# A change to a kernel

A Trainium2 kernel in raw Bass. Each change is traced through the code before it is run; then its result is given, and at the end why.

## The inputs

The reference program's inputs, by name, type and shape:

~~~text
L0_attn_x: float32 [8, 512, 128]
L0_attn_Wq: float32 [128, 128]
L0_attn_bq: float32 [128]
L0_attn_Wk: float32 [128, 128]
L0_attn_bk: float32 [128]
L0_attn_Wv: float32 [128, 128]
L0_attn_bv: float32 [128]
L0_attn_gamma: float32 [128]
L0_attn_beta: float32 [128]
L0_ffn_ln_scale: float32 [128]
L0_ffn_ln_bias: float32 [128]
L0_ffn_attn_w: float32 [128, 128]
L0_ffn_attn_b: float32 [128]
L0_ffn_gate_w: float32 [8, 128]
L0_ffn_w1: float32 [8, 128, 512]
L0_ffn_b1: float32 [8, 512]
L0_ffn_w2: float32 [8, 512, 128]
L0_ffn_b2: float32 [8, 128]
L0_ffn_next_w: float32 [128, 128]
L0_ffn_next_b: float32 [128]
~~~

## The kernel

This version passes the check below. Parts that the changes do not touch are left out, as marked.

~~~python
from contextlib import ExitStack
import concourse.bass as bass
from concourse import mybir
F32 = mybir.dt.float32
BF16 = mybir.dt.bfloat16
I32 = mybir.dt.int32
ALU = mybir.AluOpType
ACT = mybir.ActivationFunctionType
AX = mybir.AxisListType
P = 128
B, T, C = 8, 512, 128
HEADS, DH = 16, 8
E, HID = 8, 512
MB = 2
NT = B * T // P
TB = T // P
STEPS = B // MB
MT = NT // MB
GROUPS = ((0, 2 * TB), (2 * TB, NT - 2 * TB))
EC = T // 2
HC = HID // P
G = 4
NG = HEADS // G
PARTS = 3
VW = DH + 1
SPLIT = PARTS * PARTS * DH
MROW = SPLIT
BIG = 2.0 ** 100
SCALE = float(DH) ** -0.5
RSQRT_SEED = 0x5F3759DF
TOP12 = -4096
class Tokens:
    def __init__(self, eng):
        self.eng, self.counts = eng, {}
    def next(self, sem, n=1):
        key = id(sem)
        count = self.counts.get(key, (sem, 0))[1] + n
        self.counts[key] = (sem, count)
        return count
    def settle(self):
        for sem, count in self.counts.values():
            self.eng.sem_inc(sem, -count)
        self.counts = {}
def rsqrt_newton(link, dve, y, t, a, steps):
# ... lines 45 to 61 left out
def build(nc, x, wq, wk, wv, wattn, wnext, w1, w2, cols, rows, out):
    with ExitStack() as ctx:
        build_program(nc, ctx, x, wq, wk, wv, wattn, wnext, w1, w2, cols, rows, out)
def build_program(nc, ctx, x, wq, wk, wv, wattn, wnext, w1, w2, cols, rows, out):
    def sb(name, shape, dt=F32, where=ctx):
        return where.enter_context(nc.sbuf_tensor(name, shape, dt))
    def sem(name):
        return ctx.enter_context(nc.semaphore(name))
    x_tiles = x.rearrange("b (n p) c -> p (b n) c", p=P)
    out_tiles = out.rearrange("b (n p) c -> p (b n) c", p=P)
    parts_dram = nc.dram_tensor("parts_scratch", (B, 2, PARTS, DH, HEADS, T), BF16, kind="Internal").ap()
    mask_dram = nc.dram_tensor("mask_scratch", (NT, P), BF16, kind="Internal").ap()
    x_all = sb("x_all", [P, NT, C])
    xn_all = sb("xn_all", [P, NT, C])
    gate_all = sb("gate_all", [P, NT, C])
    v_all = sb("v_all", [P, NT, HEADS * VW])
    zero_all = sb("zero_all", [P, NT])
    live_all = sb("live_all", [P, NT])
    ones_b = sb("ones_b", [PARTS, T], BF16)
    ident = sb("ident", [P, P])
    ident_b = sb("ident_b", [P, P], BF16)
    causal = sb("causal", [P, P], BF16)
    causalT = sb("causalT", [P, P], BF16)
    rows_sb = sb("rows_sb", [P, 4, C])
    banks = ctx.enter_context(nc.psum_tensor("banks", [P, 8, 512], F32))
    with ExitStack() as one:
        def s1(name, shape, dt=F32):
            return sb(name, shape, dt, one)
        wq_sb, wk_sb, wv_sb = s1("wq_sb", [P, C]), s1("wk_sb", [P, C]), s1("wv_sb", [P, C])
        wattn_sb, wnext_sb = s1("wattn_sb", [P, C]), s1("wnext_sb", [P, C])
        w1_sb = s1("w1_sb", [P, E, HID])
        w2_sb = s1("w2_sb", [P, E, HC, C])
        cols_sb = s1("cols_sb", [P, cols.shape[1]])
        bq, bk, ln_scale, ln_bias, attn_b = (cols_sb[:, k:k + 1] for k in range(5))
        b2 = [cols_sb[:, 5 + e:6 + e] for e in range(E)]
        b1 = [[cols_sb[:, 5 + E + HC * e + j:6 + E + HC * e + j] for j in range(HC)] for e in range(E)]
# ... lines 98 to 100 left out
        bias_rows = s1("bias_rows", [P, 2, C], BF16)
        s16, s8, s4 = s1("s16", [P, NT, 16]), s1("s8", [P, NT, 2, 4]), s1("s4", [P, NT, 4])
        s2 = s1("s2", [P, NT, 2])
        win = s1("win", [P, NT, 4])
        small = s1("small", [P, 16, NT])
        cen = s1("cen", [P, NT, C])
        work = s1("work", [P, NT, C])
        quo = s1("quo", [P, TB, C])
        qhi = s1("qhi", [P, TB, C])
        qlo = s1("qlo", [P, TB, C])
        xn_st = s1("xn_st", [P, STEPS, TB, C])
        xl_st = s1("xl_st", [P, STEPS, TB, C])
        norm2 = s1("norm2", [P, STEPS, 2, TB])
        xnT = s1("xnT", [P, 2, T])
        xlT = s1("xlT", [P, T])
        xaP = s1("xaP", [P, T])
        xaT = s1("xaT", [P, T])
        hid = s1("hid", [P, 2, HC, EC])
        eoT = s1("eoT", [P, T])
        full = s1("full", [P, 2, T])
        rest = s1("rest", [P, 2, T])
        parts = s1("parts", [P, 2, PARTS, T], BF16)
        gel = s1("gel", [P, T])
        tah = s1("tah", [P, T])
        mask_b = s1("mask_b", [P, NT], BF16)
        maskT = s1("maskT", [NT, P], BF16)
        TRX, TRL, QB, KB, VB, XB, H0B = range(7)
        x_in = [sem(f"x_in{k}") for k in range(len(GROUPS))]
        rows_in, bias_ready = sem("rows_in"), sem("bias_ready")
        var_ready, pool_self = sem("var_ready"), sem("pool_self")
        w_in, w_ffn_in = sem("w_in"), sem("w_ffn_in")
        blank, consts = sem("blank"), sem("consts")
        dve_self, act_self = sem("dve_self"), sem("act_self")
        xn_ready, sums_ready = sem("xn_ready"), sem("sums_ready")
        xl_ready, xn_kept = sem("xl_ready"), [sem(f"xn_kept{n}") for n in range(STEPS)]
        keep_ready = sem("keep_ready")
        norm_free = sem("norm_free")
        trx_done, trl_done = sem("trx_done"), sem("trl_done")
        q_done, k_done, v_done = sem("q_done"), sem("k_done"), sem("v_done")
        xa_done, h_done, eo_done, next_done = sem("xa_done"), sem("h_done"), sem("eo_done"), sem("next_done")
        xnT_ready, xlT_ready = sem("xnT_ready"), sem("xlT_ready")
        split_ready, mid_ready = sem("split_ready"), sem("mid_ready")
        xaP_ready, hid_ready, eoT_ready = sem("xaP_ready"), sem("hid_ready"), sem("eoT_ready")
        tah_ready, vb_free = sem("tah_ready"), sem("vb_free")
        rest_ready, low_ready = sem("rest_ready"), sem("low_ready")
        xaT_ready, gate_done = sem("xaT_ready"), sem("gate_done")
        parts_out = [sem("q_parts_out"), sem("k_parts_out")]
        mask_ready, maskT_done, maskT_ready, mask_out = (sem(n) for n in (
            "mask_ready", "maskT_done", "maskT_ready", "mask_out"))
        mean, var, a, y, t, s, sh, sl, r, nr, rem, v2, y2 = (small[:, k, :] for k in range(13))
        def variances(link, eng, group):
            t0, n = group
            at = slice(t0, t0 + n)
            xg, tt = x_all[:, at, :], eng.tensor_tensor
            row_sum(link, tt, mean[:, at], s16[:, at, :], s8[:, at, :, :], s4[:, at, :], s2[:, at, :], xg)
# ... lines 156 to 166 left out
        with nc.Block() as block:
            @block.sync
            def _(sp):
                for k, (t0, n) in enumerate(GROUPS):
                    sp.dma_start(x_all[:, t0:t0 + n, :], x_tiles[:, t0:t0 + n, :]).then_inc(x_in[k], 16)
                    if k == 0:
                        sp.dma_start(rows_sb[:, :, :],
                                     rows.unsqueeze(0).broadcast_to([P, 4, C])).then_inc(rows_in, 16)
                    if k == 1:
                        for dst, src in ((wq_sb, wq), (wk_sb, wk), (wattn_sb, wattn), (wv_sb, wv), (wnext_sb, wnext)):
                            sp.dma_start(dst[:, :], src).then_inc(w_in, 16)
                        sp.dma_start(cols_sb[:, :], cols).then_inc(w_in, 16)
                sp.dma_start(w1_sb[:, :, :], w1.rearrange("e d h -> d e h")).then_inc(w_ffn_in, 16)
                sp.dma_start(w2_sb[:, :, :, :].rearrange("p e j d -> p (e j) d"),
                             w2.rearrange("e (j p) d -> p (e j) d", p=P)).then_inc(w_ffn_in, 16)
                with sp.Fori(0, MB) as m:
                    tok = Tokens(sp)
                    for n in range(STEPS):
                        sp.wait_ge(keep_ready, tok.next(keep_ready))
                        sp.dma_start(xn_all[:, bass.ds(m * MT + TB * n, TB), :], xn_st[:, n]).then_inc(xn_kept[n], 16)
                        for o in range(2):
                            sp.wait_ge(low_ready, tok.next(low_ready))
                            for k in range(PARTS):
                                dst = parts_dram[bass.ds(m * STEPS + n, 1), o, k].rearrange("b d h t -> (b h) d t")
                                sp.dma_start(dst, parts[:, o, k, :]).then_inc(parts_out[o], 16)
                    tok.settle()
                sp.wait_ge(maskT_ready, 1)
                sp.dma_start(mask_dram, maskT[:, :]).then_inc(mask_out, 16)
                sp.wait_ge(mask_out, 16)
            @block.gpsimd
            def _(pool):
                pool.memset(ident[:, :], 0.0).then_inc(blank, 1)
                pool.memset(ident_b[:, :], 0.0).then_inc(blank, 1)
                pool.memset(causal[:, :], 0.0).then_inc(blank, 1)
                pool.memset(causalT[:, :], 0.0).then_inc(blank, 1)
# ... lines 202 to 204 left out
                pool.wait_ge(blank, 7)
                for t in (ident, ident_b):
                    pool.affine_select(out=t[:, :], in_=t[:, :], compare_op=ALU.not_equal, fill=1.0, base=0,
                                       pattern=[[-1, P]], channel_multiplier=1).then_inc(blank, 1)
# ... lines 209 to 213 left out
                pool.wait_ge(blank, 12)
                pool.sem_inc(consts, 2)
                pool.sem_inc(gate_done, 1)
                chain = [0]
                def link(ins):
                    chain[0] += 1
                    ins.then_inc(pool_self, 1)
                    pool.wait_ge(pool_self, chain[0])
# ... lines 222 to 227 left out
                for p in range(PARTS):
                    on_p = slice(32 * p, 32 * p + 1)
                    link(pool.tensor_copy(bias_rows[on_p, :, :], bias_part[on_p, p]))
                pool.sem_inc(bias_ready, 1)
                pool.wait_ge(x_in[1], 16)
                variances(link, pool, GROUPS[1])
                pool.sem_inc(var_ready, 1)
                def rows3(t):
                    return t[:, :].rearrange("p (n c) -> p n c", c=C)
                def attended_rows(tok, n):
                    pool.wait_ge(xaP_ready, tok.next(xaP_ready))
                    pool.tensor_tensor(xaT[:, :], xaP[:, :], xnT[:, n % 2, :], ALU.add).then_inc(xaT_ready, 1)
                def gate(tok, m, n):
                    pool.wait_ge(tah_ready, tok.next(tah_ready))
                    pool.tensor_tensor(tah[:, :], tah[:, :], gel[:, :], ALU.mult).then_inc(blank, 1)
                    pool.wait_ge(blank, 1)
                    pool.sem_inc(blank, -1)
                    pool.tensor_tensor(gate_all[:, bass.ds(m * (STEPS * TB) + n * TB, TB), :],
                                       rows3(tah), rows3(gel), ALU.add).then_inc(gate_done, 1)
                pool.sem_inc(blank, -12)
                with pool.Fori(0, MB) as m:
                    tok = Tokens(pool)
                    for n in range(STEPS):
                        if n > 0:
                            attended_rows(tok, n)
                        for o in range(2):
                            pool.wait_ge(split_ready, tok.next(split_ready))
                            pool.tensor_tensor(rest[:, o, :], full[:, o, :], parts[:, o, 0, :],
                                               ALU.subtract).then_inc(rest_ready, 1)
                        if n == 0:
                            attended_rows(tok, n)
                        else:
                            gate(tok, m, n - 1)
                        for o in range(2):
                            pool.wait_ge(mid_ready, tok.next(mid_ready))
                            pool.tensor_tensor(parts[:, o, 2, :], rest[:, o, :], parts[:, o, 1, :],
                                               ALU.subtract).then_inc(low_ready, 1)
                    gate(tok, m, STEPS - 1)
                    tok.settle()
            @block.vector
            def _(dve):
                chain = [0]
                def link(ins):
                    chain[0] += 1
                    ins.then_inc(dve_self, 1)
                    dve.wait_ge(dve_self, chain[0])
                tt = dve.tensor_tensor
                def roots(group):
                    at = slice(group[0], group[0] + group[1])
                    a_, y_, t_, s_, sh_, sl_, r_, nr_, rem_ = (v[:, at] for v in (a, y, t, s, sh, sl, r, nr, rem))
                    rsqrt_newton(link, dve, y_, t_, a_, 3)
                    link(tt(s_, a_, y_, ALU.mult))
                    link(dve.tensor_scalar(sh_.bitcast(I32), s_.bitcast(I32), TOP12, None, ALU.bitwise_and))
                    link(tt(sl_, s_, sh_, ALU.subtract))
                    link(tt(t_, sh_, sh_, ALU.mult))
                    link(tt(rem_, a_, t_, ALU.subtract))
                    link(tt(t_, sh_, sl_, ALU.mult))
                    link(dve.scalar_tensor_tensor(out=rem_, in0=t_, scalar=-2.0, in1=rem_, op0=ALU.mult, op1=ALU.add))
                    link(tt(t_, sl_, sl_, ALU.mult))
                    link(tt(rem_, rem_, t_, ALU.subtract))
                    link(tt(t_, rem_, y_, ALU.mult))
                    link(dve.scalar_tensor_tensor(out=s_, in0=t_, scalar=0.5, in1=s_, op0=ALU.mult, op1=ALU.add))
                    link(dve.tensor_scalar(sh_.bitcast(I32), s_.bitcast(I32), TOP12, None, ALU.bitwise_and))
                    link(tt(sl_, s_, sh_, ALU.subtract))
                    link(dve.reciprocal(r_, s_))
                    link(dve.tensor_scalar(nr_, r_, -1.0, None, ALU.mult))
                def quotients(m, n):
                    tiles = slice(m * MT + TB * n, m * MT + TB * n + TB)
                    cu, wu = cen[:, tiles, :], work[:, tiles, :]
                    link(tt(quo[:, :, :], cu, r[:, tiles].unsqueeze(2).broadcast_to([P, TB, C]), ALU.mult))
                    link(dve.tensor_scalar(qhi[:, :, :].bitcast(I32), quo[:, :, :].bitcast(I32), TOP12, None, ALU.bitwise_and))
                    link(tt(qlo[:, :, :], quo[:, :, :], qhi[:, :, :], ALU.subtract))
                    if m > 0:
                        dve.wait_ge(norm_free, n + 1)
                        dve.wait_ge(xn_kept[n], 16)
                    for in0, by, in1, op, dst in (
                            (qhi, sh, cu, ALU.subtract, wu), (qlo, sh, wu, ALU.add, wu),
                            (qhi, sl, wu, ALU.add, wu), (qlo, sl, wu, ALU.add, wu),
                            (wu, nr, quo, ALU.add, xn_st[:, n])):
                        for k in range(TB):
                            at = m * MT + TB * n + k
                            ins = dve.scalar_tensor_tensor(out=dst[:, k, :], in0=in0[:, k, :], scalar=by[:, at:at + 1],
                                                           in1=in1[:, k, :], op0=ALU.mult, op1=op)
                        link(ins)
                    dve.sem_inc(xn_ready, 1)
                    dve.sem_inc(keep_ready, 1)
                def second_roots(group):
                    at = slice(group[0], group[0] + group[1])
                    link(dve.tensor_scalar(v2[:, at], var[:, at], 1.0 / C, None, ALU.mult))
                    link(tt(v2[:, at], v2[:, at], r[:, at], ALU.mult))
                    link(tt(v2[:, at], v2[:, at], r[:, at], ALU.mult))
                    link(dve.tensor_scalar(v2[:, at], v2[:, at], 1e-5, None, ALU.add))
                    rsqrt_newton(link, dve, y2[:, at], t[:, at], v2[:, at], 3)
                def sums(m, n):
                    tiles = slice(m * MT + TB * n, m * MT + TB * n + TB)
                    row_sum(link, tt, rem[:, tiles], s16[:, tiles, :], s8[:, tiles, :, :], s4[:, tiles, :],
                            s2[:, tiles, :], xn_st[:, n])
                    link(dve.scalar_tensor_tensor(out=norm2[:, n, 1], in0=rem[:, tiles], scalar=-1.0 / C,
                                                  in1=y2[:, tiles], op0=ALU.mult, op1=ALU.mult))
                    link(dve.tensor_copy(norm2[:, n, 0], y2[:, tiles]))
                    dve.sem_inc(sums_ready, 1)
                    link(dve.tensor_scalar(zero_all[:, tiles], rem[:, tiles], 0.0, None, ALU.is_equal))
                dve.wait_ge(x_in[0], 16)
                variances(link, dve, GROUPS[0])
                roots(GROUPS[0])
                quotients(0, 0)
                second_roots(GROUPS[0])
                sums(0, 0)
                quotients(0, 1)
                sums(0, 1)
                dve.wait_ge(var_ready, 1)
                roots(GROUPS[1])
                quotients(0, 2)
                second_roots(GROUPS[1])
                sums(0, 2)
                quotients(0, 3)
                sums(0, 3)
                for n in range(STEPS):
                    quotients(1, n)
                    sums(1, n)
                link(dve.tensor_scalar(live_all[:, :], zero_all[:, :], -1.0, 1.0, ALU.mult, ALU.add))
                dve.tensor_scalar(mask_b[:, :], zero_all[:, :], -BIG, None, ALU.mult).then_inc(mask_ready, 1)
            @block.scalar
            def _(act):
                act.wait_ge(w_in, 16 * 6)
                act.wait_ge(consts, 1)
                act.sem_inc(vb_free, 1)
                act.sem_inc(parts_out[0], 16 * PARTS)
                act.sem_inc(parts_out[1], 16 * PARTS)
                with act.Fori(0, MB) as m:
                    tok = Tokens(act)
                    def second_norm(n):
                        act.wait_ge(sums_ready, tok.next(sums_ready))
                        for k in range(TB):
                            ins = act.activation(xl_st[:, n, k, :], xn_st[:, n, k, :], ACT.Identity,
                                                 bias=norm2[:, n, 1, k:k + 1], scale=norm2[:, n, 0, k:k + 1])
                        ins.then_inc(xl_ready, 1)
                    def norm_out(n):
                        act.wait_ge(trx_done, tok.next(trx_done))
                        act.activation(xnT[:, n % 2, :], banks[:, TRX, :], ACT.Copy).then_inc(xnT_ready, 1)
                    def second_out():
                        act.wait_ge(trl_done, tok.next(trl_done))
                        act.activation(xlT[:, :], banks[:, TRL, :], ACT.Identity, bias=ln_bias,
                                       scale=ln_scale).then_inc(xlT_ready, 1)
                    def product_out():
                        act.wait_ge(xa_done, tok.next(xa_done))
                        act.activation(xaP[:, :], banks[:, XB, :], ACT.Identity, bias=attn_b).then_inc(xaP_ready, 1)
                    def gelu_out(n):
                        act.wait_ge(next_done, tok.next(next_done))
                        act.wait_ge(gate_done, tok.next(gate_done))
                        act.activation(gel[:, :], banks[:, VB, :], ACT.Gelu).then_inc(act_self, 1)
                        act.wait_ge(act_self, tok.next(act_self))
                        act.sem_inc(vb_free, 1)
                        if n + 1 < STEPS:
                            product_out()
                        act.activation(tah[:, :], gel[:, :], ACT.Tanh, scale=0.5).then_inc(tah_ready, 1)
                    norm_out(0)
                    for n in range(STEPS):
                        for o, bias, done in ((0, bq, q_done), (1, bk, k_done)):
                            act.wait_ge(done, tok.next(done))
                            act.wait_ge(parts_out[o], tok.next(parts_out[o], 16 * PARTS))
                            act.activation(full[:, o, :], banks[:, QB + o, :], ACT.Relu, bias=bias)
                            act.activation(parts[:, o, 0, :], banks[:, QB + o, :], ACT.Relu,
                                           bias=bias).then_inc(split_ready, 1)
                        act.wait_ge(v_done, tok.next(v_done))
                        at = bass.ds(m * (STEPS * TB) + n * TB, TB)
                        act.activation(v_all[:, at, :].rearrange("p n (h w) -> p n h w", w=VW)[:, :, :, 0:DH],
                                       banks[:, VB, :].rearrange("p (n h d) -> p n h d", n=TB, d=DH),
                                       ACT.Relu).then_inc(vb_free, 1)
                        if n == 0:
                            second_norm(0)
                            second_out()
                            product_out()
                        for h in range(2):
                            bank = H0B if h == 0 else QB
                            for j in range(HC):
                                if j % 2 == 0:
                                    act.wait_ge(h_done, tok.next(h_done))
                                ins = act.activation(hid[:, h, j, :],
                                                     banks[:, bank + j // 2, EC * (j % 2):EC * (j % 2) + EC],
                                                     ACT.Gelu, bias=b1[2 * n + h][j])
                            ins.then_inc(hid_ready, 1)
                            act.wait_ge(rest_ready, tok.next(rest_ready))
                            act.activation(parts[:, h, 1, :], rest[:, h, :], ACT.Copy).then_inc(mid_ready, 1)
                        if n + 1 < STEPS:
                            second_norm(n + 1)
                        act.wait_ge(eo_done, tok.next(eo_done))
                        for h in range(2):
                            ins = act.activation(eoT[:, EC * h:EC * h + EC], banks[:, XB, EC * h:EC * h + EC],
                                                 ACT.Identity, bias=b2[2 * n + h])
                        ins.then_inc(eoT_ready, 1)
                        if n + 1 < STEPS:
                            second_out()
                            norm_out(n + 1)
                        gelu_out(n)
                    tok.settle()
                act.wait_ge(maskT_done, 1)
                act.activation(maskT[:, :], banks[:, TRX, :].bitcast(BF16)[0:NT, 0:P],
                               ACT.Copy).then_inc(maskT_ready, 1)
            @block.tensor
            def _(pe):
                mm = pe.matmul
                pe.wait_ge(w_in, 16 * 6)
                pe.wait_ge(consts, 2)
                with pe.Fori(0, MB) as m:
                    tok = Tokens(pe)
                    def transposes(n, ready, rows_u, bank, done):
                        pe.wait_ge(ready, tok.next(ready))
                        for k in range(TB):
                            ins = pe.transpose(banks[:, bank, P * k:P * k + P], rows_u[:, n, k, :], ident[:, :])
                        ins.then_inc(done, 1)
                    def normed(n):
                        transposes(n, xn_ready, xn_st, TRX, trx_done)
                    def second_normed(n):
                        transposes(n, xl_ready, xl_st, TRL, trl_done)
                    def attn_product():
                        pe.wait_ge(xlT_ready, tok.next(xlT_ready))
                        mm(banks[:, XB, :], wattn_sb[:, :], xlT[:, :], start=True, stop=True).then_inc(xa_done, 1)
                    def bias_first(row):
                        mm(banks[:, VB, :], ones_p[:, :], bias_rows[:, row:row + 1, :].broadcast_to([P, TB, C]),
                           start=True, stop=False)
                    def next_product():
                        pe.wait_ge(eoT_ready, tok.next(eoT_ready))
                        bias_first(1)
                        for k in range(TB):
                            ins = mm(banks[:, VB, P * k:P * k + P], eoT[:, P * k:P * k + P], wnext_sb[:, :],
                                     start=False, stop=(k == TB - 1))
                        ins.then_inc(next_done, 1)
                    normed(0)
                    for n in range(STEPS):
                        xT = xnT[:, n % 2, :]
                        pe.wait_ge(xnT_ready, tok.next(xnT_ready))
                        mm(banks[:, QB, :], wq_sb[:, :], xT, start=True, stop=True).then_inc(q_done, 1)
                        mm(banks[:, KB, :], wk_sb[:, :], xT, start=True, stop=True).then_inc(k_done, 1)
                        pe.wait_ge(vb_free, tok.next(vb_free))
                        if n == 0:
                            pe.wait_ge(bias_ready, 1)
                        bias_first(0)
                        for k in range(TB):
                            ins = mm(banks[:, VB, P * k:P * k + P], xT[:, P * k:P * k + P], wv_sb[:, :],
                                     start=False, stop=(k == TB - 1))
                        ins.then_inc(v_done, 1)
                        if n == 0:
                            second_normed(0)
                            attn_product()
                        pe.wait_ge(xaT_ready, tok.next(xaT_ready))
                        if n == 0:
                            pe.wait_ge(w_ffn_in, 32)
                        for h in range(2):
                            bank = H0B if h == 0 else QB
                            if h == 1:
                                pe.wait_ge(vb_free, tok.next(vb_free))
                            for j in range(HC):
                                ins = mm(banks[:, bank + j // 2, EC * (j % 2):EC * (j % 2) + EC],
                                         w1_sb[:, 2 * n + h, P * j:P * j + P], xaT[:, EC * h:EC * h + EC],
                                         start=True, stop=True)
                                if h == 0 and j == 0:
                                    ins.then_inc(norm_free, 1)
                                if j % 2 == 1:
                                    ins.then_inc(h_done, 1)
                        for h in range(2):
                            pe.wait_ge(hid_ready, tok.next(hid_ready))
                            for j in range(HC):
                                ins = mm(banks[:, XB, EC * h:EC * h + EC], w2_sb[:, 2 * n + h, j, :],
                                         hid[:, h, j, :], start=(j == 0), stop=(j == HC - 1))
                        ins.then_inc(eo_done, 1)
                        if n + 1 < STEPS:
                            second_normed(n + 1)
                            normed(n + 1)
                        next_product()
                        if n + 1 < STEPS:
                            attn_product()
                    tok.settle()
                pe.wait_ge(mask_ready, 1)
                pe.transpose(banks[:, TRX, :].bitcast(BF16)[0:NT, 0:P], mask_b[:, :],
                             ident_b[:, :]).then_inc(maskT_done, 1)
    with ExitStack() as two:
        def s2b(name, shape, dt=F32):
            return sb(name, shape, dt, two)
        STACK = MROW + 1 + PARTS
        UNIT_DMAS = 16 * (PARTS + 3)
        SCHUNKS = ([(3, (h,)) for h in range(G)] + [(2, (h,)) for h in range(G)]
                   + [(1, (0, 1)), (1, (2, 3)), (0, (0, 1)), (0, (2, 3))])
        KCHUNKS = [(TB - 1 - q, heads) for q, heads in SCHUNKS]
        NCH, RING = len(SCHUNKS), 3
# ... lines 513 to 543 left out
        ot_done, ots_ready, otr_done = sem("ot_done"), sem("ots_ready"), sem("otr_done")
        dve_self, act_self, pool_self = sem("dve_self2"), sem("act_self2"), sem("pool_self2")
        mx_ready, stats_ready, res_free, out_ready, out_stored, out_free = (sem(n) for n in (
            "mx_ready", "stats_ready", "res_free", "out_ready", "out_stored", "out_free"))
        with nc.Block() as block:
            @block.sync
            def _(sp):
                def load(b, g):
                    heads = slice(G * g, G * g + G)
                    for p in range(PARTS):
                        src = parts_dram[bass.ds(b, 1), 0, p, :, heads, :].rearrange("b d h t -> (b d) (h t)")
                        rows_p = slice(PARTS * DH * p, PARTS * DH * (p + 1))
                        sp.dma_start(qx[rows_p, g].rearrange("p h t -> p (h t)"),
                                     src.unsqueeze(0).broadcast_to([PARTS, DH, G * T])).then_inc(stack_in[g], 16)
                    src = parts_dram[bass.ds(b, 1), 1, :, :, heads, :].rearrange("b p d h t -> (b p d) (h t)")
                    sp.dma_start(kx[0:SPLIT, g].rearrange("p h t -> p (h t)"),
                                 src.unsqueeze(0).broadcast_to([PARTS, PARTS * DH, G * T])).then_inc(stack_in[g], 16)
                    src = mask_dram[bass.ds(b * TB, TB), :].rearrange("n t -> (n t)")
                    sp.dma_start(kx[MROW:MROW + 1, g],
                                 src.unsqueeze(0).unsqueeze(0).broadcast_to([1, G, T])).then_inc(stack_in[g], 16)
                    sp.dma_start(vg[:, g], v_all[:, bass.ds(b * TB, TB), G * VW * g:G * VW * (g + 1)]
                                 ).then_inc(stack_in[g], 16)
                def maxima(tok, g):
                    sp.wait_ge(mT_ready, tok.next(mT_ready))
                    sp.dma_start(qx[MROW + 1:STACK, g].rearrange("p h (n t) -> p (h n) t", t=P),
                                 mT[:, g % 2, :]).then_inc(mrow_in[g % 2], 16)
                def batch(b, first, last):
                    tok = Tokens(sp)
                    for g in range(NG):
                        if g > 0 and not last:
                            sp.wait_ge(slot_free[g - 1], tok.next(slot_free[g - 1]))
                            load(b + 1, g - 1)
                        if g == 0 and not first:
                            sp.wait_ge(slot_free[NG - 1], tok.next(slot_free[NG - 1]))
                            load(b, NG - 1)
                        if not (last and g == NG - 1):
                            maxima(tok, (g + 1) % NG)
                        if g == 3 and not first:
                            store(tok, b - 1)
                    if last:
                        store(tok, b)
                    tok.settle()
                def store(tok, b):
                    sp.wait_ge(out_ready, tok.next(out_ready))
                    sp.dma_start(out_tiles[:, bass.ds(b * TB, TB), :], mixed[:, :, :]).then_inc(out_stored, 16)
                    sp.wait_ge(out_stored, tok.next(out_stored, 16))
                    sp.sem_inc(out_free, 1)
                sp.dma_start(qx[MROW:MROW + 1].rearrange("p g h t -> p (g h) t"),
                             ones_b[0:1, :].unsqueeze(1).broadcast_to([1, HEADS, T])).then_inc(ones_in, 16)
                sp.dma_start(kx[MROW + 1:STACK].rearrange("p g h t -> p (g h) t"),
                             ones_b[:, :].unsqueeze(1).broadcast_to([PARTS, HEADS, T])).then_inc(ones_in, 16)
                for g in range(NG):
                    load(0, g)
                tok = Tokens(sp)
                maxima(tok, 0)
                tok.settle()
                batch(0, True, False)
                with sp.Fori(1, B - 1) as b:
                    batch(b, False, False)
                batch(B - 1, False, True)
            @block.gpsimd
            def _(pool):
                pool.sem_inc(out_free, 1)
                tt = pool.tensor_tensor
                def link(ins):
                    ins.then_inc(pool_self, 1)
                    pool.wait_ge(pool_self, 1)
                    pool.sem_inc(pool_self, -1)
                def maxima(tok, u):
                    pool.wait_ge(mx_ready, tok.next(mx_ready))
                    part = [mparts[:, u % 2, p] for p in range(PARTS)]
                    link(pool.tensor_scalar(mneg[:, 0], mx[:, u % 2].rearrange("p h n -> p (h n)"), -1.0, None, ALU.mult))
                    link(pool.tensor_copy(part[0], mneg[:, 0]))
                    link(tt(mneg[:, 1], mneg[:, 0], part[0], ALU.subtract))
                    link(pool.tensor_copy(part[1], mneg[:, 1]))
                    tt(part[2], mneg[:, 1], part[1], ALU.subtract).then_inc(mparts_ready, 1)
                def mix_out(tok, b):
                    at = bass.ds(b * TB, TB)
                    var, y = seed[:, 0], seed[:, 1]
                    pool.wait_ge(stats_ready, tok.next(stats_ready))
                    for _ in range(3):
                        link(tt(newton[:, :], y, y, ALU.mult))
                        link(tt(newton[:, :], newton[:, :], var, ALU.mult))
                        link(pool.tensor_scalar(newton[:, :], newton[:, :], -0.5, 1.5, ALU.mult, ALU.add))
                        link(tt(y, y, newton[:, :], ALU.mult))
                    link(tt(mix[:, 0], res[:, :, :], aggr[:, :, 0:1].broadcast_to([P, TB, C]), ALU.subtract))
                    link(tt(mix[:, 1], mix[:, 0], y.unsqueeze(2).broadcast_to([P, TB, C]), ALU.mult))
                    pool.sem_inc(res_free, 1)
                    link(tt(mix[:, 0], mix[:, 1], half[:, 0:1, :].broadcast_to([P, TB, C]), ALU.mult))
                    link(tt(mix[:, 1], mix[:, 0], half[:, 1:2, :].broadcast_to([P, TB, C]), ALU.add))
                    link(tt(mix[:, 0], mix[:, 1], gate_all[:, at, :], ALU.mult))
                    pool.wait_ge(out_free, tok.next(out_free))
                    tt(mixed[:, :, :], mix[:, 0], x_all[:, at, :], ALU.add).then_inc(out_ready, 1)
                def batch(b, first, last):
                    tok = Tokens(pool)
                    for g in range(NG):
                        if not (last and g >= NG - 2):
                            maxima(tok, g + 2)
                        if g == 1 and not first:
                            mix_out(tok, b - 1)
                    if last:
                        mix_out(tok, b)
                    tok.settle()
                tok = Tokens(pool)
                for u in range(2):
                    maxima(tok, u)
                tok.settle()
                batch(0, True, False)
                with pool.Fori(1, B - 1) as b:
                    batch(b, False, False)
                batch(B - 1, False, True)
# ... lines 655 to 657 left out
                def link(ins):
                    chain[0] += 1
                    ins.then_inc(dve_self, 1)
                    dve.wait_ge(dve_self, chain[0])
                def unlink():
                    dve.sem_inc(dve_self, -chain[0])
                    chain[0] = 0
# ... lines 665 to 739 left out
            def _(act):
                def maxima(tok, u):
                    act.wait_ge(mt_done, tok.next(mt_done))
                    act.activation(mT[:, u % 2, :], banks[:, MISC, :].bitcast(BF16)[0:PARTS * G * TB, 0:P],
                                   ACT.Copy).then_inc(act_self, 1)
                    act.wait_ge(act_self, tok.next(act_self))
                    act.sem_inc(mT_ready, 1)
                    act.sem_inc(misc_free, 1)
                def output(tok):
                    act.wait_ge(ot_done, tok.next(ot_done))
                    act.activation(ots[:, :], banks[:, OT, :], ACT.Copy).then_inc(ots_ready, 1)
                def weights(k, h0, nh):
                    n = T - P * k
                    return pt[:, PT0[k] + h0 * n:PT0[k] + (h0 + nh) * n]
                def batch(b, first, last):
                    tok = Tokens(act)
                    for g in range(NG):
                        for j, (k, heads) in enumerate(KCHUNKS):
                            act.wait_ge(st_done, tok.next(st_done))
                            if heads[0] == 0 and k < TB - 1:
                                act.wait_ge(p_free, tok.next(p_free))
                            act.activation(weights(k, heads[0], len(heads)),
                                           banks[:, ST0 + j % RING, 0:(T - P * k) * len(heads)],
                                           ACT.Exp, scale=SCALE).then_inc(exp_done, 1)
                            if j == 2 and not (first and g == 0):
                                output(tok)
                            if j == 4 and not (last and g == NG - 1):
                                maxima(tok, g + 1)
                    if last:
                        output(tok)
                    tok.settle()
                act.sem_inc(exp_done, RING)
                act.sem_inc(p_free, 3)
                tok = Tokens(act)
                maxima(tok, 0)
                tok.settle()
                batch(0, True, False)
                with act.Fori(1, B - 1) as b:
                    batch(b, False, False)
                batch(B - 1, False, True)
            @block.tensor
            def _(pe):
# ... lines 782 to 791 left out
                def maxima(tok, u):
                    pe.wait_ge(mparts_ready, tok.next(mparts_ready))
                    pe.wait_ge(misc_free, tok.next(misc_free))
                    pe.transpose(banks[:, MISC, :].bitcast(BF16)[0:PARTS * G * TB, 0:P],
                                 mparts[:, u % 2].rearrange("p a b -> p (a b)"), ident_b[:, :]).then_inc(mt_done, 1)
                def keys(tok, g, j, behind):
                    k, heads = KCHUNKS[j]
# ... lines 799 to 808 left out
                def values(g, k):
                    n = T - P * k
                    for h in range(G):
                        ins = mm(banks[32 * h:32 * h + VW, OT, P * k:T], vg[:, g, k, VW * h:VW * h + VW],
                                 pt[:, PT0[k] + h * n:PT0[k] + h * n + n], start=(k == 0), stop=(k == TB - 1),
                                 skip_group_check=True)
                    ins.then_inc(ot_done if k == TB - 1 else p_free, 1)
                def outputs(tok):
                    pe.wait_ge(ots_ready, tok.next(ots_ready))
                    pe.wait_ge(misc_free, tok.next(misc_free))
                    for k in range(TB):
                        ins = pe.transpose(banks[:, MISC, P * k:P * k + P], ots[:, P * k:P * k + P], ident[:, :])
                    ins.then_inc(otr_done, 1)
# ... lines 822 to 863 left out
_COLS = ["L0_attn_bq", "L0_attn_bk", "L0_ffn_ln_scale", "L0_ffn_ln_bias", "L0_ffn_attn_b"]
_ROWS = ["L0_attn_bv", "L0_ffn_next_b", "L0_attn_gamma", "L0_attn_beta"]
def kernel(**inputs):
# ... lines 867 to 881 left out
    for name, v in arrays.items():
        v = np.ascontiguousarray(v)
        maps[f"in_{name}_dram"] = v
        args.append(nc.dram_tensor(f"in_{name}_dram", v.shape, mybir.dt.from_np(v.dtype), kind="ExternalInput").ap())
    args.append(nc.dram_tensor("out_0_dram", (B, T, C), F32, kind="ExternalOutput").ap())
# ... lines 887 to 890 left out
~~~

## The check

Each version is built for the chip and then run in the instruction-level simulator with its race detector on. The run must end, and the outputs must be finite and agree with the reference within bounds. A version can fail by a data race, a semaphore race, a deadlock, NaN or inf, wrong values, a read of memory that it has not written, or a refusal by the build. The simulator fills memory that was never written with NaN and refuses most reads of bytes that still belong to an earlier tile. The race detector takes semaphore waits and drains, with what follows from them, as order. Queue order serves between TensorE's matmuls and transposes, except in the row-tile case below; on another engine it does not order a compute instruction's write after an earlier compute instruction's read, whatever the distance. It also counts as data races, when nothing orders them, two engines on one PSUM bank and 32-partition quadrant, reads included; two matmuls from different row tiles of one tiling mode into one bank and quadrant; and two Pool instructions in which different Q7 cores both read or both write the same 16 partitions, the cores being counted from each operand's start partition. A wait on an engine's compute instruction covers its earlier compute instructions. Most reads of SBUF or PSUM bytes last written under another tensor's name are refused, padding included.

## Change 1, to the kernel above

~~~diff
--- before.py
+++ after.py
@@ -16,7 +16,7 @@
 TB = T // P
 STEPS = B // MB
 MT = NT // MB
-GROUPS = ((0, 2 * TB), (2 * TB, NT - 2 * TB))
+GROUPS = ((0, 3 * TB), (3 * TB, NT - 3 * TB))
 EC = T // 2
 HC = HID // P
 G = 4
@@ -123,7 +123,6 @@
         gel = s1("gel", [P, T])
         tah = s1("tah", [P, T])
         mask_b = s1("mask_b", [P, NT], BF16)
-        maskT = s1("maskT", [NT, P], BF16)
         TRX, TRL, QB, KB, VB, XB, H0B = range(7)
         x_in = [sem(f"x_in{k}") for k in range(len(GROUPS))]
         rows_in, bias_ready = sem("rows_in"), sem("bias_ready")
@@ -145,8 +144,7 @@
         rest_ready, low_ready = sem("rest_ready"), sem("low_ready")
         xaT_ready, gate_done = sem("xaT_ready"), sem("gate_done")
         parts_out = [sem("q_parts_out"), sem("k_parts_out")]
-        mask_ready, maskT_done, maskT_ready, mask_out = (sem(n) for n in (
-            "mask_ready", "maskT_done", "maskT_ready", "mask_out"))
+        mask_ready, mask_out = sem("mask_ready"), sem("mask_out")
         mean, var, a, y, t, s, sh, sl, r, nr, rem, v2, y2 = (small[:, k, :] for k in range(13))
         def variances(link, eng, group):
             t0, n = group
@@ -190,8 +188,8 @@
                                 dst = parts_dram[bass.ds(m * STEPS + n, 1), o, k].rearrange("b d h t -> (b h) d t")
                                 sp.dma_start(dst, parts[:, o, k, :]).then_inc(parts_out[o], 16)
                     tok.settle()
-                sp.wait_ge(maskT_ready, 1)
-                sp.dma_start(mask_dram, maskT[:, :]).then_inc(mask_out, 16)
+                sp.wait_ge(mask_ready, 1)
+                sp.dma_start(mask_dram.rearrange("n p -> p n"), mask_b[:, :]).then_inc(mask_out, 16)
                 sp.wait_ge(mask_out, 16)
             @block.gpsimd
             def _(pool):
@@ -248,15 +246,12 @@
                 with pool.Fori(0, MB) as m:
                     tok = Tokens(pool)
                     for n in range(STEPS):
-                        if n > 0:
-                            attended_rows(tok, n)
+                        attended_rows(tok, n)
                         for o in range(2):
                             pool.wait_ge(split_ready, tok.next(split_ready))
                             pool.tensor_tensor(rest[:, o, :], full[:, o, :], parts[:, o, 0, :],
                                                ALU.subtract).then_inc(rest_ready, 1)
-                        if n == 0:
-                            attended_rows(tok, n)
-                        else:
+                        if n > 0:
                             gate(tok, m, n - 1)
                         for o in range(2):
                             pool.wait_ge(mid_ready, tok.next(mid_ready))
@@ -333,18 +328,19 @@
                 quotients(0, 0)
                 second_roots(GROUPS[0])
                 sums(0, 0)
-                quotients(0, 1)
-                sums(0, 1)
+                for n in range(1, STEPS - 1):
+                    quotients(0, n)
+                    sums(0, n)
                 dve.wait_ge(var_ready, 1)
                 roots(GROUPS[1])
-                quotients(0, 2)
+                quotients(0, STEPS - 1)
                 second_roots(GROUPS[1])
-                sums(0, 2)
-                quotients(0, 3)
-                sums(0, 3)
+                sums(0, STEPS - 1)
                 for n in range(STEPS):
                     quotients(1, n)
                     sums(1, n)
+                dve.sem_inc(xn_ready, 1)
+                dve.sem_inc(sums_ready, 1)
                 link(dve.tensor_scalar(live_all[:, :], zero_all[:, :], -1.0, 1.0, ALU.mult, ALU.add))
                 dve.tensor_scalar(mask_b[:, :], zero_all[:, :], -BIG, None, ALU.mult).then_inc(mask_ready, 1)
             @block.scalar
@@ -354,34 +350,38 @@
                 act.sem_inc(vb_free, 1)
                 act.sem_inc(parts_out[0], 16 * PARTS)
                 act.sem_inc(parts_out[1], 16 * PARTS)
+                def second_norm(tok, n):
+                    act.wait_ge(sums_ready, tok.next(sums_ready))
+                    for k in range(TB):
+                        ins = act.activation(xl_st[:, n, k, :], xn_st[:, n, k, :], ACT.Identity,
+                                             bias=norm2[:, n, 1, k:k + 1], scale=norm2[:, n, 0, k:k + 1])
+                    ins.then_inc(xl_ready, 1)
+                def norm_out(tok, n):
+                    act.wait_ge(trx_done, tok.next(trx_done))
+                    act.activation(xnT[:, n % 2, :], banks[:, TRX, :], ACT.Copy).then_inc(xnT_ready, 1)
+                def second_out(tok):
+                    act.wait_ge(trl_done, tok.next(trl_done))
+                    act.activation(xlT[:, :], banks[:, TRL, :], ACT.Identity, bias=ln_bias,
+                                   scale=ln_scale).then_inc(xlT_ready, 1)
+                def product_out(tok):
+                    act.wait_ge(xa_done, tok.next(xa_done))
+                    act.activation(xaP[:, :], banks[:, XB, :], ACT.Identity, bias=attn_b).then_inc(xaP_ready, 1)
+                def gelu_out(tok):
+                    act.wait_ge(next_done, tok.next(next_done))
+                    act.wait_ge(gate_done, tok.next(gate_done))
+                    act.activation(gel[:, :], banks[:, VB, :], ACT.Gelu).then_inc(act_self, 1)
+                    act.wait_ge(act_self, tok.next(act_self))
+                    act.sem_inc(vb_free, 1)
+                    product_out(tok)
+                    act.activation(tah[:, :], gel[:, :], ACT.Tanh, scale=0.5).then_inc(tah_ready, 1)
+                tok = Tokens(act)
+                norm_out(tok, 0)
+                second_norm(tok, 0)
+                second_out(tok)
+                product_out(tok)
+                tok.settle()
                 with act.Fori(0, MB) as m:
                     tok = Tokens(act)
-                    def second_norm(n):
-                        act.wait_ge(sums_ready, tok.next(sums_ready))
-                        for k in range(TB):
-                            ins = act.activation(xl_st[:, n, k, :], xn_st[:, n, k, :], ACT.Identity,
-                                                 bias=norm2[:, n, 1, k:k + 1], scale=norm2[:, n, 0, k:k + 1])
-                        ins.then_inc(xl_ready, 1)
-                    def norm_out(n):
-                        act.wait_ge(trx_done, tok.next(trx_done))
-                        act.activation(xnT[:, n % 2, :], banks[:, TRX, :], ACT.Copy).then_inc(xnT_ready, 1)
-                    def second_out():
-                        act.wait_ge(trl_done, tok.next(trl_done))
-                        act.activation(xlT[:, :], banks[:, TRL, :], ACT.Identity, bias=ln_bias,
-                                       scale=ln_scale).then_inc(xlT_ready, 1)
-                    def product_out():
-                        act.wait_ge(xa_done, tok.next(xa_done))
-                        act.activation(xaP[:, :], banks[:, XB, :], ACT.Identity, bias=attn_b).then_inc(xaP_ready, 1)
-                    def gelu_out(n):
-                        act.wait_ge(next_done, tok.next(next_done))
-                        act.wait_ge(gate_done, tok.next(gate_done))
-                        act.activation(gel[:, :], banks[:, VB, :], ACT.Gelu).then_inc(act_self, 1)
-                        act.wait_ge(act_self, tok.next(act_self))
-                        act.sem_inc(vb_free, 1)
-                        if n + 1 < STEPS:
-                            product_out()
-                        act.activation(tah[:, :], gel[:, :], ACT.Tanh, scale=0.5).then_inc(tah_ready, 1)
-                    norm_out(0)
                     for n in range(STEPS):
                         for o, bias, done in ((0, bq, q_done), (1, bk, k_done)):
                             act.wait_ge(done, tok.next(done))
@@ -394,10 +394,6 @@
                         act.activation(v_all[:, at, :].rearrange("p n (h w) -> p n h w", w=VW)[:, :, :, 0:DH],
                                        banks[:, VB, :].rearrange("p (n h d) -> p n h d", n=TB, d=DH),
                                        ACT.Relu).then_inc(vb_free, 1)
-                        if n == 0:
-                            second_norm(0)
-                            second_out()
-                            product_out()
                         for h in range(2):
                             bank = H0B if h == 0 else QB
                             for j in range(HC):
@@ -409,40 +405,40 @@
                             ins.then_inc(hid_ready, 1)
                             act.wait_ge(rest_ready, tok.next(rest_ready))
                             act.activation(parts[:, h, 1, :], rest[:, h, :], ACT.Copy).then_inc(mid_ready, 1)
-                        if n + 1 < STEPS:
-                            second_norm(n + 1)
+                        second_norm(tok, (n + 1) % STEPS)
                         act.wait_ge(eo_done, tok.next(eo_done))
                         for h in range(2):
                             ins = act.activation(eoT[:, EC * h:EC * h + EC], banks[:, XB, EC * h:EC * h + EC],
                                                  ACT.Identity, bias=b2[2 * n + h])
                         ins.then_inc(eoT_ready, 1)
-                        if n + 1 < STEPS:
-                            second_out()
-                            norm_out(n + 1)
-                        gelu_out(n)
+                        second_out(tok)
+                        norm_out(tok, (n + 1) % STEPS)
+                        gelu_out(tok)
                     tok.settle()
-                act.wait_ge(maskT_done, 1)
-                act.activation(maskT[:, :], banks[:, TRX, :].bitcast(BF16)[0:NT, 0:P],
-                               ACT.Copy).then_inc(maskT_ready, 1)
             @block.tensor
             def _(pe):
                 mm = pe.matmul
                 pe.wait_ge(w_in, 16 * 6)
                 pe.wait_ge(consts, 2)
+                def transposes(tok, n, ready, rows_u, bank, done):
+                    pe.wait_ge(ready, tok.next(ready))
+                    for k in range(TB):
+                        ins = pe.transpose(banks[:, bank, P * k:P * k + P], rows_u[:, n, k, :], ident[:, :])
+                    ins.then_inc(done, 1)
+                def normed(tok, n):
+                    transposes(tok, n, xn_ready, xn_st, TRX, trx_done)
+                def second_normed(tok, n):
+                    transposes(tok, n, xl_ready, xl_st, TRL, trl_done)
+                def attn_product(tok):
+                    pe.wait_ge(xlT_ready, tok.next(xlT_ready))
+                    mm(banks[:, XB, :], wattn_sb[:, :], xlT[:, :], start=True, stop=True).then_inc(xa_done, 1)
+                tok = Tokens(pe)
+                normed(tok, 0)
+                second_normed(tok, 0)
+                attn_product(tok)
+                tok.settle()
                 with pe.Fori(0, MB) as m:
                     tok = Tokens(pe)
-                    def transposes(n, ready, rows_u, bank, done):
-                        pe.wait_ge(ready, tok.next(ready))
-                        for k in range(TB):
-                            ins = pe.transpose(banks[:, bank, P * k:P * k + P], rows_u[:, n, k, :], ident[:, :])
-                        ins.then_inc(done, 1)
-                    def normed(n):
-                        transposes(n, xn_ready, xn_st, TRX, trx_done)
-                    def second_normed(n):
-                        transposes(n, xl_ready, xl_st, TRL, trl_done)
-                    def attn_product():
-                        pe.wait_ge(xlT_ready, tok.next(xlT_ready))
-                        mm(banks[:, XB, :], wattn_sb[:, :], xlT[:, :], start=True, stop=True).then_inc(xa_done, 1)
                     def bias_first(row):
                         mm(banks[:, VB, :], ones_p[:, :], bias_rows[:, row:row + 1, :].broadcast_to([P, TB, C]),
                            start=True, stop=False)
@@ -453,7 +449,6 @@
                             ins = mm(banks[:, VB, P * k:P * k + P], eoT[:, P * k:P * k + P], wnext_sb[:, :],
                                      start=False, stop=(k == TB - 1))
                         ins.then_inc(next_done, 1)
-                    normed(0)
                     for n in range(STEPS):
                         xT = xnT[:, n % 2, :]
                         pe.wait_ge(xnT_ready, tok.next(xnT_ready))
@@ -467,9 +462,6 @@
                             ins = mm(banks[:, VB, P * k:P * k + P], xT[:, P * k:P * k + P], wv_sb[:, :],
                                      start=False, stop=(k == TB - 1))
                         ins.then_inc(v_done, 1)
-                        if n == 0:
-                            second_normed(0)
-                            attn_product()
                         pe.wait_ge(xaT_ready, tok.next(xaT_ready))
                         if n == 0:
                             pe.wait_ge(w_ffn_in, 32)
@@ -491,16 +483,11 @@
                                 ins = mm(banks[:, XB, EC * h:EC * h + EC], w2_sb[:, 2 * n + h, j, :],
                                          hid[:, h, j, :], start=(j == 0), stop=(j == HC - 1))
                         ins.then_inc(eo_done, 1)
-                        if n + 1 < STEPS:
-                            second_normed(n + 1)
-                            normed(n + 1)
+                        second_normed(tok, (n + 1) % STEPS)
+                        normed(tok, (n + 1) % STEPS)
                         next_product()
-                        if n + 1 < STEPS:
-                            attn_product()
+                        attn_product(tok)
                     tok.settle()
-                pe.wait_ge(mask_ready, 1)
-                pe.transpose(banks[:, TRX, :].bitcast(BF16)[0:NT, 0:P], mask_b[:, :],
-                             ident_b[:, :]).then_inc(maskT_done, 1)
     with ExitStack() as two:
         def s2b(name, shape, dt=F32):
             return sb(name, shape, dt, two)
~~~

### Trace

1. Hunks in order.
- GROUPS: (0,8),(8,24) becomes (0,12),(12,20); affects `x_in`, `variances`, `roots`, `second_roots`.
- `maskT` goes, with semaphores `maskT_done` and `maskT_ready`.
- SP: waits `mask_ready`, then stores `mask_b` [128,32] through `mask_dram.rearrange("n p -> p n")`.
- Pool: `attended_rows` leads every step, n=0 included; gate only for n>0.
- DVE: quotients/sums for n=0,1,2 before `var_ready`, n=3 after; one extra `xn_ready` and `sums_ready` at the end.
- ACT: `norm_out(0)`, `second_norm(0)`, `second_out`, `product_out` move before the loop; inside, the next step's work runs for `(n+1) % STEPS` always; mask copy removed.
- PE: the same for `normed`, `second_normed`, `attn_product` (TRX, TRL, XB); mask transpose removed.

2. Groups. TB=4, NT=32, MT=16. `quotients(0,n)` uses tiles 4n..4n+3: n=0,1,2 cover 0..11, exactly group 0; n=3 uses 12..15, after `roots(GROUPS[1])`. `second_roots(GROUPS[0])` comes before `sums(0,0)`, and that of group 1 before `sums(0,3)`, so `y2` is written first. Does DVE touch Pool's `s16`, `work` columns early? Before `dve.wait_ge(var_ready, 1)` its slices stop at tile 11, while Pool holds 12..31. The bodies of `variances` and `row_sum` are partly left out; the printed calls use group slices. `len(GROUPS)` stays 2, so the weight loads under `k == 1` still occur.

3. Counts of `xn_ready`. DVE: 8 plus 1 = 9. PE: 1 before the loop, settled, then 4 per trip over 2 trips = 9. At m=0, n=3 the wait for 4 means increments 2..5 in all, the fifth being `quotients(1,0)`: the right data. At m=1, n=3 it is the added one. `sums_ready` goes the same way on ACT: 1+8 against 9.

4. Other counts. `trx_done`, `trl_done`, `xa_done`: PE gives 1+4+4, ACT waits 1+4+4. `xl_ready` and `xlT_ready`: 9 and 9. `xnT_ready`: ACT gives 9, PE waits 8. `xaP_ready`: 9 against Pool's 8. Does the leftover 1 in these two satisfy a later wait wrongly? `sem()` enters `ctx`, which outlives both phases, and no printed later wait names them. During the loops each surplus increment is precisely the next step's. Each settle is issued by the engine that waited, after its waits.

5. Can `xn_st[:, 0]` be overwritten too early? `quotients(1,0)` waits `norm_free` 1 and `xn_kept[0]` 16. `norm_free` comes from PE's first FFN matmul of step 0, behind `xaT_ready`, behind `xaP_ready`, behind ACT's `product_out`, which follows `second_norm(0)`. PE's transposes of `xn_st[:,0]` precede in PE order, and TensorE matmuls complete in order. For n=1..3 the readers run in step n-1, before `norm_free` n+1. After `quotients(1,3)` nothing writes `xn_st`, so the tail's reads of `[:,0]` face no writer. `norm2[:, 0]`, rewritten in `sums(1,0)`, falls behind the same wait.

6. Deadlock at m=0, n=3. ACT waits `sums_ready` for `sums(1,0)`. DVE needs `var_ready` (Pool gives it before its loop), `norm_free` 1 (PE step 0) and `xn_kept[0]` (SP's first DMA in its loop). All are earlier. At m=1, n=3 the dummies need `quotients(1,3)`: `norm_free` 4 comes at m=0 n=3 before PE waits for `quotients(1,0)`, and `xn_kept[3]` needs SP to pass `keep_ready` of steps 0..3, which DVE gives before `quotients(1,0)`, and `low_ready` of steps 0..2, which Pool gives before step 3. No cycle.

7. Deadlock at the start. PE prologue: transpose, wait `xl_ready`; ACT: `norm_out`, `second_norm`, `second_out`; PE: `attn_product`; ACT: `product_out`. None waits on Pool beyond `consts`. Pool's first `attended_rows` then needs only `xaP_ready`, and ACT gives that before its loop. At the end of m=0 Pool finishes `gate(0,3)` on `tah_ready`, issued after `product_out`, whose `xa_done` needs `second_out`; then in m=1 it takes `xaP_ready`.

8. `xnT` slots. At n=3 `norm_out` writes slot 0, last read by step 2: PE's matmuls, covered by the step-2 `v_done` wait; Pool's add, covered by `xaT_ready` through PE's `h_done`. Step 3 uses slot 1. In the prologue slot 0 is written before `xaP`, so Pool's wait on `xaP_ready`, a later ACT instruction, covers it.

9. PSUM. TRL: PE rewrites after `xl_ready`, whose ACT instruction follows `second_out` of the previous step. TRX: rewritten after PE passed `xnT_ready` for the current step; at m=0 n=3 that was the step-3 wait. XB: `attn_product` follows `next_product`, which waited `eoT_ready`, so the reads of XB are over; the next FFN output into XB waits `hid_ready`, after `product_out` on ACT. TRX is no longer borrowed for the mask, so the tail's `normed(0)` meets nothing.

10. SBUF single buffers. `xlT`: rewritten after ACT waited `xa_done` of the earlier product. `xaP`: rewritten after `xa_done`, behind PE's FFN, behind Pool's `xaT_ready`. `xaT` for the next step: Pool waits `xaP_ready`, behind `xa_done`, and PE's FFN readers precede that. `xl_st[:,0]` at m=0 n=3: PE's prologue read ended before `trl_done`, which ACT waited on.

11. Pool's order at n=0. `attended_rows` now precedes the `rest` subtractions. It writes only `xaT`, which no Pool instruction reads, and reads ACT data. No Pool-to-Pool dependency across cores is added.

12. Removed waits: PE on `mask_ready`, ACT on `maskT_done`, SP on `maskT_ready`. The last is replaced by SP on `mask_ready`, attached to the DVE write of `mask_b`; its input `zero_all` is behind `link`. The tail's work ends covered: `xa_done` is waited by ACT, and the final tanh's `tah_ready`, later than the dummy `xaP` write, by Pool. How the block's end orders the phases is not printed, but no uncovered new access remains there.

13. The mask DMA. Source [128,32] bf16, destination steps 1 over p and 128 over n: element (p,n) lands at n*128+p, the layout that the transpose gave and that `load` reads as `(n t)`. Last destination dim strided: the Trainium skill's DMA page says this lowers to one descriptor per element, 4096 in all, 256 per engine plus the completion one, far below 65,535. No cast, SP queue, SBUF partitions in dim 0, each destination element named once. It is slow, not wrong by that page. Whether the builder wants a permission for a non-contiguous last dim is not shown. `mask_out` 16 is waited before phase two.

14. Values. The copied mask is 0 or -2^100, exact in bf16, as before. The dummy products reach no output: `xnT`, `xlT`, `xaP` are not read afterwards. All tail reads are of written bytes.

15. Weighing. No ordering, count or value fault emerged. The riskiest new access is the rewrite of `xn_st[:, n]` against the earlier-shifted reads, closed by `dve.wait_ge(norm_free, n + 1)`; beside it stands the element-strided mask store, whose only doubt is a builder check. A pass is expected.

Verdict before the run: it passes the check (chance of passing: 77 in 100).

### Result

The version was refused by the build.

~~~text
ValueError: Your last dimension for mask_scratch ap.ap=[[1, 128], [128, 32]] isn't contiguous! This results in O(n) DMAs for 1 element each. Fix or silence with `dma_start(..., allow_slow_non_contiguous=True)` or `with nc.allow_non_contiguous_dma(reason=...)`, which add [1, 1] padding
  line 874, in kernel: build(nc, *args)
  line 64, in build: build_program(nc, ctx, x, wq, wk, wv, wattn, wnext, w1, w2, cols, rows, out)
  line 166, in build_program: @block.sync
  line 192, in _: sp.dma_start(mask_dram.rearrange("n p -> p n"), mask_b[:, :]).then_inc(mask_out, 16)
~~~

## Trying a fix

Step 13 left the builder's rule open. The message gives the destination of `sp.dma_start(mask_dram.rearrange("n p -> p n"), mask_b[:, :])` as [[1, 128], [128, 32]]: 128 partitions at step 1, then 32 tiles at step 128 elements. The last step is not 1, so the build refuses one-element runs. The change set this off by dropping `maskT`. The DRAM layout cannot be turned instead, since `load` reads contiguous `(n t)` rows. A repair can transpose on chip again and store `maskT`, without a permission. TRX no longer serves unguarded: the tail's `norm_out` reads it and PE never waits for that ninth `xnT_ready`. TRL does: the last `attn_product` waited `xlT_ready`, so `second_out` has read it.

~~~diff
--- before.py
+++ after.py
@@ -124,4 +124,5 @@
         tah = s1("tah", [P, T])
         mask_b = s1("mask_b", [P, NT], BF16)
+        maskT = s1("maskT", [NT, P], BF16)
         TRX, TRL, QB, KB, VB, XB, H0B = range(7)
         x_in = [sem(f"x_in{k}") for k in range(len(GROUPS))]
@@ -145,5 +146,6 @@
         xaT_ready, gate_done = sem("xaT_ready"), sem("gate_done")
         parts_out = [sem("q_parts_out"), sem("k_parts_out")]
-        mask_ready, mask_out = sem("mask_ready"), sem("mask_out")
+        mask_ready, maskT_done, maskT_ready, mask_out = (sem(n) for n in (
+            "mask_ready", "maskT_done", "maskT_ready", "mask_out"))
         mean, var, a, y, t, s, sh, sl, r, nr, rem, v2, y2 = (small[:, k, :] for k in range(13))
         def variances(link, eng, group):
@@ -189,6 +191,6 @@
                                 sp.dma_start(dst, parts[:, o, k, :]).then_inc(parts_out[o], 16)
                     tok.settle()
-                sp.wait_ge(mask_ready, 1)
-                sp.dma_start(mask_dram.rearrange("n p -> p n"), mask_b[:, :]).then_inc(mask_out, 16)
+                sp.wait_ge(maskT_ready, 1)
+                sp.dma_start(mask_dram, maskT[:, :]).then_inc(mask_out, 16)
                 sp.wait_ge(mask_out, 16)
             @block.gpsimd
@@ -416,4 +418,7 @@
                         gelu_out(tok)
                     tok.settle()
+                act.wait_ge(maskT_done, 1)
+                act.activation(maskT[:, :], banks[:, TRL, :].bitcast(BF16)[0:NT, 0:P],
+                               ACT.Copy).then_inc(maskT_ready, 1)
             @block.tensor
             def _(pe):
@@ -489,4 +494,7 @@
                         attn_product(tok)
                     tok.settle()
+                pe.wait_ge(mask_ready, 1)
+                pe.transpose(banks[:, TRL, :].bitcast(BF16)[0:NT, 0:P], mask_b[:, :],
+                             ident_b[:, :]).then_inc(maskT_done, 1)
     with ExitStack() as two:
         def s2b(name, shape, dt=F32):
~~~

The store again has 32 rows of 128 contiguous elements on both sides. `maskT` and its two semaphores fitted before the change. The chain DVE, PE, ACT, SP uses each semaphore once, and TRL is free after the last `xlT_ready` wait. The remaining risk is a fault that the refusal hid: the pipelined prologue and tail, or left-out lines that assume the old groups or lend a buffer. The printed counts balance, so a pass is likely. Chance of passing: 83 in 100.

The patched version passed the check.

The run confirms the restored transpose through TRL and, in the simulator only, since the patched version was not run on a chip, the pipelined loops. It cures the fault and gives up only the direct store from `mask_b`. "The printed counts balance" is false: `xnT_ready` and `xaP_ready` are given 9 times and waited 8. KB would also serve, its last reads being covered by `hid_ready`. The try's doubt about left-out lines stayed a guess.

## Why change 1 failed

The deciding rule comes from the message: for a raw Bass DMA like this one, the builder refuses a pattern whose last dim is strided (here step 128) unless the call or its context gives a permission. The Trainium skill's DMA page gives the cost, one descriptor per element, and advises a contiguous last dim. Before the change, the PE transpose and the ACT copy put the mask into tile-major rows, so the store to plain `mask_dram` ran along contiguous elements.

On a chip. The build refuses this version, so no program exists and nothing reaches a chip.

The trace in hindsight. The false step is the forecast of step 15, "A pass is expected". Step 13 is right about the cost but stopped short of the rule. It saw the "Last destination dim strided" and held only that "It is slow, not wrong by that page". It left open "Whether the builder wants a permission for a non-contiguous last dim is not shown", and step 15 kept that doubt yet forecast a pass. The printed code gave signs: the new `dma_start` names no permission, and other printed DRAM patterns, such as `x_tiles`, `out_tiles` and the `parts_dram` stores, keep a contiguous last dim.

Step 14 is also loose: `xlT` is read after its last write, by the tail's `attn_product(tok)`, which feeds `xaP`; that `xaP` goes unread, so no output changes. The counts of steps 3 and 4 hold on recount. The patched version passed, so no second fault showed behind the refusal.

To carry over. When a DMA's DRAM side is rearranged in raw Bass, as here to replace an on-chip transpose, write out its [step, count] pairs; if the last dim has a count above 1 and a step above 1 and neither the call nor its context gives a permission, expect the builder to refuse it, whatever the descriptor count.
